# A change to a kernel

A Trainium2 kernel in raw Bass. Each change is traced through the code before it is run; then its result is given, and at the end why.

## The inputs

From the reference program:

~~~python
kernel_name = 'mk_flamingo_gated_d2_seqx_r8_1cd242'
~~~

The reference program's inputs, by name, type and shape:

~~~text
x: float32 [32, 128, 128]
ctx_1024: float32 [32, 77, 128]
g_xattn: float32 [2]
g_ffn: float32 [2]
L0_xattn_wq: float32 [128, 1024]
L0_xattn_wk: float32 [128, 1024]
L0_xattn_wv: float32 [128, 1024]
L0_xattn_wo: float32 [1024, 128]
L0_xattn_bo: float32 [128]
L0_xattn_w1: float32 [128, 512]
L0_xattn_b1: float32 [512]
L0_xattn_w2: float32 [512, 128]
L0_xattn_b2: float32 [128]
L0_xattn_ln1_g: float32 [128]
L0_xattn_ln1_b: float32 [128]
L0_xattn_ln2_g: float32 [128]
L0_xattn_ln2_b: float32 [128]
L0_ffn_gate_w: float32 [64, 128]
L0_ffn_gate_bias: float32 [64]
L0_ffn_Wg: float32 [64, 88, 128]
L0_ffn_Wu: float32 [64, 88, 128]
L0_ffn_Wd: float32 [64, 128, 88]
L0_ffn_Sg: float32 [176, 128]
L0_ffn_Su: float32 [176, 128]
L0_ffn_Sd: float32 [128, 176]
L1_xattn_Wq: float32 [32, 128]
L1_xattn_bq: float32 [32]
L1_xattn_Wk: float32 [32, 128]
L1_xattn_bk: float32 [32]
L1_xattn_Wv: float32 [128, 128]
L1_xattn_bv: float32 [128]
L1_ffn_scale: float32 [128]
L1_ffn_gate_w: float32 [16, 128]
L1_ffn_gate_b: float32 [16]
L1_ffn_mlp1_w: float32 [16, 256, 128]
L1_ffn_mlp1_b: float32 [16, 256]
L1_ffn_mlp2_w: float32 [16, 128, 128]
L1_ffn_mlp2_b: float32 [16, 128]
~~~

## The kernel

This version passes the check below. Parts that the changes do not touch are left out, as marked.

~~~python
import math
from contextlib import ExitStack
import numpy as np
import concourse.bass as bass
from concourse import mybir
F32 = mybir.dt.float32
BF16 = mybir.dt.bfloat16
I32 = mybir.dt.int32
U32 = mybir.dt.uint32
ALU = mybir.AluOpType
ACT = mybir.ActivationFunctionType
AX_X = mybir.AxisListType.X
P = 128
D = 128
B = 32
NC_CTX = 77
H, DH = 16, 64
MLP = 512
E, NG, EI = 64, 8, 88
# ... lines 20 to 23 left out
CHUNKS = 2
TC = B // CHUNKS
G = 4
GC = TC // G
# ... lines 28 to 30 left out
GONE = -1e30
# ... lines 32 to 34 left out
R_LN1G, R_LN1B, R_BO, R_B2, R_BV, R_GBIAS, R_GB1, R_END = 0, 128, 256, 384, 512, 640, 704, 720
C_ID, C_UP, C_STEP, C_SLOT, C_HOT = 0, 128, 256, 272, 274
class Steps:
# ... lines 38 to 44 left out
    def step(self, ins):
        self.done(ins)
        self.wait()
    def loop(self, lo, hi, body, per):
        start = self.base + self.k
        with self.eng.Fori(lo, hi) as i:
            self.base, self.k = (i - lo) * per + start, 0
            body(i)
            assert self.k == per, self.k
        self.base, self.k = start + (hi - lo) * per, 0
def build(nc, a):
    one = lambda i: bass.ds(i, 1)
    ctx = ExitStack()
    with ctx:
        def sb(name, shape, dt=F32):
            return ctx.enter_context(nc.sbuf_tensor("sb_" + name, shape, dt))
        def sem(name):
            return ctx.enter_context(nc.semaphore(name))
        X = sb("X", [P, B, D])
        Yf = sb("Y", [P, B * D])
        Y = Yf[:, :].rearrange("p (b d) -> p b d", b=B)
        XR = sb("XR", [P, TC, D])
        WGU = sb("WGU", [P, E, 1 + 2 * EI])
        RW_ = sb("RW", [P, E * D])
        WD = RW_[0:EI, :].rearrange("p (e d) -> p e d", e=E)
        CTX = RW_[0:NC_CTX, 0:B * D].rearrange("p (b d) -> p b d", b=B)
        WVT = RW_[0:DH, B * D:B * D + H * D].rearrange("p (h d) -> p h d", h=H)
        WO = RW_[0:DH, B * D + H * D:B * D + 2 * H * D].rearrange("p (h d) -> p h d", h=H)
        AW = sb("AW", [P, 4096])
        WQ, WK = AW[:, 0:1024], AW[:, 1024:2048]
        WH = AW[:, 2048:4096].rearrange("p (h d) -> p h d", h=H)
        A1 = sb("A1", [P, 7 * 1024])
        RT5 = sb("RT5", [P, 5 * 1024])
        W1 = sb("W1", [P, MLP])
        W2 = sb("W2", [P, MLP])
        VEC = sb("VEC", [P, V_END])
        ROWS = sb("ROWS", [P, R_END])
        CON = sb("CON", [P, C_HOT])
        TG = sb("TG", [P, 4])
        GWT = sb("GWT", [P, E])
        SGW = sb("SGW", [P, 4, EI])
        SDW = sb("SDW", [EI, 2, D])
# ... lines 87 to 93 stand in the diff
        ZT = sb("ZT", [P, G * D])
        BS = sb("BS", [P, TC, 6])
        ST = sb("ST", [P, 7, TC])
        BSX = sb("BSX", [P, 2, TC, 6])
        STX = sb("STX", [P, 3, 2, TC])
        STW = sb("STW", [P, 4, 2, TC])
        N2 = sb("N2", [P, 2 * H])
        RN = sb("RN", [P, 2 * H])
        NT = sb("NT", [P, 4, E])
        PAUSE = sb("PAUSE", [P, 1])
        NSC = sb("NSC", [P, B])
        PS = ctx.enter_context(nc.psum_tensor("PS", [P, 8, 512], F32))
# ... lines 106 to 113 left out
        XT4 = [A1[:, 512 * i:512 * (i + 1)] for i in range(GC)]
# ... lines 115 to 117 left out
        RS, RC, RA, RB, RK = (RT5[:, 1024 * i:1024 * (i + 1)] for i in range(5))
# ... lines 119 to 130 left out
        RBC = RW_[:, :].rearrange("p (e n) -> p e n", e=E1)
# ... lines 132 to 160 left out
        ld_c, ld_w, ld_m, ld_r, ld_wgu, ld_wd, ld_l = (sem(n) for n in (
            "ld_const", "ld_attn", "ld_mlp", "ld_route", "ld_wgu", "ld_wd", "ld_layer2"))
        zeroed = sem("zeroed")
        ld_x = [sem(f"ld_tokens{i}") for i in range(CHUNKS)]
        ld_first, ld_wh, ld_rows = sem("ld_first_tokens"), sem("ld_wv_wo"), sem("ld_rows")
        dstep, astep = sem("dve_step"), sem("act_step")
        gates, wh_mm, wh_ok = sem("gates"), sem("wh_mm"), sem("wh_ok")
# ... lines 168 to 172 left out
        m_z, m_t, m_te, m_h, m_he, m_o, m_x = (sem("mlp_" + n) for n in (
            "z", "zT", "zT_out", "h", "gelu", "o", "x"))
        r_z, r_t, r_te, r_l, r_gu, r_si, r_h, r_o, r_oe, r_x = (sem("rt_" + n) for n in (
            "z", "zT", "zT_out", "logit", "gu", "silu_u", "h", "o", "o_out", "x"))
        t_s, t_sel, t_rank, t_rout, t_te, t_ted, t_ter, t_rw = (sem("tab_" + n) for n in (
# ... lines 178 to 196 left out
        def bank(n, k=1, p0=0, p1=P):
            return PS[p0:p1, n:n + k, :].rearrange("p a n -> p (a n)")
# ... lines 199 to 205 left out
        ZBANK, LBANK = (0, 6), (7, 5)
        NGR = B // G
        NIT = NGR * E1
        def t3(x, n=G):
            return x.rearrange("p (t e) -> p t e", t=n)
# ... lines 211 to 235 left out
        def layer2_act(act):
            def xT(a):
                act.wait_ge(n_t, a + 1)
                nc.scalar.activation(XTL, bank(abank(a)), ACT.Copy).then_inc(n_te, 1)
            def ctxT(a):
                act.wait_ge(n_ct, a + 1)
                nc.scalar.activation(CT, bank(7)[:, 0:G * NC_CTX], ACT.Copy).then_inc(n_cte, 1)
# ... lines 243 to 261 left out
            def sums(f):
                act.wait_ge(l_y, f * E1 + (E1 + 2))
                nc.scalar.activation(AT, bank(4 + f % 2), ACT.Copy).then_inc(n_acce, 1)
# ... lines 265 to 273 left out
            def wT(r):
                act.wait_ge(n_rt, r + 1)
                nc.scalar.activation(rtf(r), bank(rbank(r), 1, 0, E1), ACT.Copy).then_inc(n_rte, 1)
# ... lines 277 to 342 left out
        def layer2_dve(dve, S, bn, stats, add_rows, add_to_x):
            v = nc.vector
            mean, rstd, both = (ST[:, i, :] for i in range(3))
            def z(a):
                if a:
                    dve.wait_ge(n_t, a)
                for t in range(G):
                    i = a % GC * G + t
                    ins = v.tensor_scalar(ZT[:, t * D:(t + 1) * D], X[:, a * G + t, :], mean[:, one(i)],
                                          rstd[:, one(i)], ALU.subtract, ALU.mult)
                ins.then_inc(n_z, 1)
            def values(a):
                dve.wait_ge(n_kv, a + 1)
                v.tensor_tensor(VP, t3(bank(7, 1, 0, NC_CTX)),
                                ROWS[0:NC_CTX, R_BV:R_BV + D].unsqueeze(1).to_broadcast([NC_CTX, G, D]),
                                ALU.add).then_inc(n_vpe, 1)
            def sigmoid(a):
                dve.wait_ge(n_se, a + 1)
                v.tensor_scalar(ZS, ZS, 0.5, 0.5, ALU.mult, ALU.add).then_inc(n_sh, 1)
            def x(a):
                dve.wait_ge(n_o, a + 1)
                v.scalar_tensor_tensor(X[:, tiles(a), :], t3(bank(7)), TG[:, 2:3], X[:, tiles(a), :], ALU.mult,
                                       ALU.add).then_inc(n_x, 1)
                dve.wait_ge(n_x, a + 1)
                bn(X, BS, ([a % GC * G + t for t in range(G)], [a * G + t for t in range(G)]))
# ... lines 368 to 373 left out
            def affine(a):
# ... lines 375 to 377 left out
                v.tensor_scalar(t1, t1, 1.0, None, ALU.add).then_inc(n_aff, 1)
            def gate(r):
# ... lines 380 to 387 left out
                v.tensor_scalar(gd, gd, -1.0, None, ALU.add).then_inc(n_d, 1)
            def chosen(r):
                gl, go, gm = gate_rows(r)
# ... lines 391 to 395 left out
            def softmax(r):
                _, ga, gb, sel = gate_flat(r)
# ... lines 398 to 404 left out
                v.tensor_tensor(t3(ga), t3(ga), sm.unsqueeze(2).to_broadcast([P, G, E1]), ALU.mult).then_inc(n_r, 1)
            def last(f):
                dve.wait_ge(n_f, f + 1)
                dve.wait_ge(n_xa, f + 1)
                v.scalar_tensor_tensor(X[:, tiles(f), :], t3(bank(spare(f + 1))), TG[:, 3:4], X[:, tiles(f), :], ALU.mult,
                                       ALU.add).then_inc(l_fin, 1)
            def weighted(k):
# ... lines 412 to 417 left out
                if k == 2:
                    dve.wait_ge(e_y, CHUNKS * SS)
                if k == 3:
                    dve.wait_ge(e_st[0], 16 * CHUNKS * SS // 2)
                v.scalar_tensor_tensor(SX[k % 4], SG[k % 2], (LIMIT + 1.0) / ALPHA, weights,
                                       ALU.mult, ALU.mult).then_inc(l_sx, 1)
# ... lines 424 to 450 left out
            def stream():
# ... lines 452 to 454 left out
                v.tensor_scalar(CAP[:, 0:E1], VEC[:, V_BM1:V_BM1 + E1], -1.0, LIMIT, ALU.mult, ALU.add).then_inc(l_cap, 1)
# ... lines 456 to 503 left out
        def layer2_pe(pe):
            mm = nc.tensor.matmul
# ... lines 506 to 522 left out
            def q(a):
                pe.wait_ge(n_te, a + 1)
                mm(bank(abank(a), 1, 0, QK), WQT, XTL, start=True, stop=True).then_inc(n_q, 1)
            def k(a):
                pe.wait_ge(n_cte, a + 1)
                mm(bank(7, 1, 0, QK)[:, 0:G * NC_CTX], WKT, CT, start=True, stop=True).then_inc(n_k, 1)
# ... lines 529 to 573 left out
            def up(j):
                if j >= 2:
                    pe.wait_ge(l_hm, j - 1)
                mm(bank(j % 4), W1E[:, j % E1, :], tt(j // E1), start=True, stop=True).then_inc(l_h, 1)
            def down(k):
# ... lines 579 to 585 left out
                mm(bank(4 + g % 2), W2E[:, e, :], SX[k % 4], start=False, stop=(e == E1 - 1)).then_inc(l_y, 1)
# ... lines 587 to 610 left out
            def stream():
                pe.wait_ge(e_hte, CHUNKS * SS)
                pe.sem_inc(l_y, 2)
                for p in range(NGR + 1):
                    a, r, f = p + 2, p + 1, p - 1
                    has_a, has_r, has_f = a < NGR, r < NGR, f >= 0
                    for e in range(E1):
# ... lines 618 to 624 left out
                        if e == 1 and has_a:
                            if p == 0:
                                pe.wait_ge(e_ye, CHUNKS * SS)
# ... lines 628 to 644 left out
                        if e == 12 and has_r:
                            wT(r)
            return early, stream
        @block.sync
        def _(sp):
            sp.dma_start(X[:, 0:G, :], a["x"][:, 0:G, :]).then_inc(ld_first, 16)
# ... lines 651 to 663 stand in the diff
                sp.dma_start(CTX[:, lo:hi, :], a["ctx"][:, lo:hi, :]).then_inc(ld_x[c], 16)
            sp.dma_start(W1[:], a["w1"]).then_inc(ld_m, 16)
            sp.dma_start(W2[:], a["w2"]).then_inc(ld_m, 16)
            sp.dma_start(GWT[:], a["gwT"]).then_inc(ld_r, 16)
            sp.dma_start(SGW[:, :, :], a["sgu"]).then_inc(ld_r, 16)
            sp.dma_start(SDW[:, :, :], a["sd"]).then_inc(ld_r, 16)
            sp.wait_ge(cbf, 1)
            for c in range(CHUNKS):
                z = ZERO.unsqueeze(1).to_broadcast([P, SLOTS, D])
# ... lines 673 to 682 left out
            def routing(g, part):
# ... lines 684 to 687 left out
                elif part:
                    sp.wait_ge(e_y, CHUNKS * SS)
                dst = RBC[:, 4 * part:4 * part + 4, :] if g + part else RB0
                src = rt_d[g:g + 1, 4 * part:4 * part + 4, :].rearrange("g e n -> g (e n)").to_broadcast([P, 4 * G * P])
                sp.dma_start(dst.rearrange("p e n -> p (e n)"), src).then_inc(l_rb[part], 16)
            def rows_of(t, step):
                return t[bass.ds(step * (G * P), G * P), :].rearrange("(p t) n -> p t n", p=P)
            for c in range(CHUNKS):
# ... lines 696 to 716 left out
                for q in range(SS // 4 - 1):
                    four(q)
                    if c == 0:
                        if q == 2:
                            sp.wait_ge(t_rw, CHUNKS)
                            for dst, name in ((WQT, "wqT1"), (WKT, "wkT1"), (WVT1, "wvT1"), (GW1, "gw1"), (B2E, "b2e")):
                                sp.dma_start(dst, a[name]).then_inc(ld_l, 16)
                        if q >= 3:
                            dst, name = (W1E, "w1e") if q % 2 else (W2E, "w2e")
                            part = slice((q - 3) // 2 * 4, (q - 3) // 2 * 4 + 4)
                            sp.dma_start(dst[:, part, :], a[name][:, part, :]).then_inc(ld_l, 16)
# ... lines 728 to 737 left out
            for p in range(NGR + 1):
# ... lines 739 to 742 left out
                if p >= 1:
                    sp.wait_ge(l_fin, p)
                    sp.dma_start(a["out"][:, tiles(p - 1), :], X[:, tiles(p - 1), :]).then_inc(l_out, 16)
# ... lines 746 to 751 left out
        def _(pool):
            def shared(c):
                for g in range(c * GC, (c + 1) * GC):
                    sil, h = SIL[g % 2], SHH[g % 2]
                    for n in range(2):
                        pool.wait_ge(r_si, g * 2 + (n + 1))
                        nc.gpsimd.tensor_tensor(h[:, n, :], sil[:, n, :], h[:, n, :], ALU.mult).then_inc(r_h, 1)
                    pool.wait_ge(r_oe, g + 1)
                    xg = X[:, g * G:(g + 1) * G, :]
                    nc.gpsimd.tensor_tensor(xg, SHO[g % 2].rearrange("p (t d) -> p t d", t=G), xg, ALU.add).then_inc(r_x, 1)
            def scatter(c):
                pool.wait_ge(t_rw, c + 1)
                pool.wait_ge(zeroed, 16 * CHUNKS)
                lo, _ = chunk_tiles(c)
                for t in range(TC):
# ... lines 767 to 773 left out
                    for k in range(TOPK):
                        pool.indirect_dma_start(
                            out=xs[c], in_=XR[:, t, :], in_offset=None,
                            out_offset=bass.IndirectOffsetOnAxis(ap=POS[:, b * TOPK + k:b * TOPK + k + 1], axis=0),
                        ).then_inc(p_sc[t % 2], 16)
            def gather(c):
                lo, hi = chunk_tiles(c)
                for i in range(2):
                    pool.wait_ge(e_st[i], 16 * (SS // 2) * (c + 1))
                for b in range(lo, hi):
# ... lines 784 to 791 left out
            for c in range(CHUNKS):
                shared(c)
                scatter(c)
            for c in range(CHUNKS):
                gather(c)
        @block.scalar
        def _(act):
            S = Steps(astep, act)
# ... lines 800 to 808 stand in the diff
                    act.wait_ge(a_t, b + 1)
                    nc.scalar.activation(QNT, PS[:, 0, 0:P], ACT.Identity,
                                         bias=VEC[:, V_LN1B:V_LN1B + 1], scale=VEC[:, V_LN1G:V_LN1G + 1])
                    nc.scalar.activation(KNT, PS[:, 0, P:P + NC_CTX], ACT.Identity,
                                         bias=VEC[:, V_LN1B:V_LN1B + 1],
# ... lines 814 to 820 left out
                def roots(b, j):
                    act.wait_ge(a_n2, b * 2 + (1 + j))
                    h = slice(j * H, (j + 1) * H)
                    nc.scalar.activation(RN[:, h], N2[:, h], ACT.Sqrt).then_inc(a_rt, 1)
                def out2(ready, done, dst, b):
                    act.wait_ge(ready, b + 1)
                    nc.scalar.activation(dst, bank(5, 2), ACT.Copy).then_inc(done, 1)
                def g_out(b, j):
                    act.wait_ge(a_g, b * 2 + (1 + j))
                    nc.scalar.activation(GB[:, 512 * j:512 * (j + 1)], bank(5 + j), ACT.Copy).then_inc(a_ge, 1)
                if c:
                    act.wait_ge(r_x, c * GC)
                qk_in(lo)
# ... lines 834 to 840 stand in the diff
                    q_sq(b + 1)
                    out2(a_p, a_pe, PB, b)
                    roots(b + 1, 0)
                    k_sq(b + 1)
                    g_out(b, 0)
                    g_out(b, 1)
                    roots(b + 1, 1)
                out2(a_qt, a_qte, QT, hi - 1)
                out2(a_p, a_pe, PB, hi - 1)
                g_out(hi - 1, 0)
                g_out(hi - 1, 1)
            def mlp(c):
                lo, hi = c * GC, (c + 1) * GC
# ... lines 854 to 864 left out
                with act.Fori(lo, hi - 1) as g:
                    z_out(g + 1)
                    gelu(g + 1)
            def route(c):
                lo = c * GC
                def z_out(i):
                    act.wait_ge(r_t, lo + i + 1)
                    nc.scalar.activation(XT4[i], bank(ZBANK[i % 2]), ACT.Copy).then_inc(r_te, 1)
                def scores(i):
                    act.wait_ge(r_l, lo + i + 1)
                    nc.scalar.activation(RS[:, 256 * i:256 * (i + 1)], bank(LBANK[i % 2])[:, 0:G * E],
                                         ACT.Sigmoid).then_inc(t_s, 1)
                def silus(i):
# ... lines 878 to 881 left out
                    for n in range(2):
                        act.wait_ge(r_gu, g * 2 + (n + 1))
                        nc.scalar.activation(SIL[g % 2][:, n, :], bank(1 + 2 * n, 1, 0, EI), ACT.Silu)
                        nc.scalar.activation(SHH[g % 2][:, n, :], bank(2 + 2 * n, 1, 0, EI), ACT.Copy).then_inc(r_si, 1)
# ... lines 886 to 891 left out
                def ranks(i):
                    act.wait_ge(t_rank, c * NRK + i + 1)
                    nc.scalar.activation(RA[:, 256 * i:256 * (i + 1)], bank(ZBANK[i % 2])[:, 0:G * E],
                                         ACT.Copy).then_inc(t_rout, 1)
# ... lines 896 to 900 left out
                scores(2)
                z_out(3)
                scores(3)
                silus(0)
                silus(1)
# ... lines 906 to 914 stand in the diff
                ranks(3)
                act.wait_ge(t_rank, (c + 1) * NRK)
                nc.scalar.activation(NT[:, 1, :], bank(7)[:, 0:E], ACT.Copy).then_inc(t_rout, 1)
            def experts(c):
                o = c * SS
                def x_out(i):
                    act.wait_ge(e_t, o + i + 1)
                    nc.scalar.activation(EXT, bank(0), ACT.Copy).then_inc(e_te, 1)
# ... lines 923 to 926 left out
                def hT_out(i, u):
                    act.wait_ge(e_ht, o + i + 2)
                    nc.scalar.activation(EHT[u], bank(5, 1, 0, EI), ACT.Copy).then_inc(e_hte, 1)
                def y_out(i, u, first=False):
                    act.wait_ge(e_y, o + i + 1)
                    if not first:
                        act.wait_ge(e_st[u], i * 8 + (16 * (o // 2) - 8 * u))
                    nc.scalar.activation(YB[u][:, :, :].rearrange("p t n -> p (t n)"), bank(6),
                                         ACT.Copy).then_inc(e_ye, 1)
# ... lines 936 to 941 left out
                def body(i, r, first=False):
                    x_out(i + 2)
                    silu(i + 1, (r + 1) % 2)
                    hT_out(i, r % 2)
                    y_out(i - 1, (r - 1) % 2, first)
                body(1, 1, c == 0)
                body(2, 2, c == 0)
# ... lines 949 to 970 left out
        def _(dve):
# ... lines 972 to 978 left out
            dve.sem_inc(m_x, 1)
# ... lines 980 to 1013 left out
            mean, rstd = ST[:, 0, :], ST[:, 1, :]
# ... lines 1015 to 1021 left out
            def stats_of(tiles):
                for t in range(tiles.start, tiles.stop):
                    ins = input_stats(t, t)
                S.done(ins)
            def attention_stats(tiles):
                S.wait()
                norms(BSX[:, :, tiles, :], STX[:, 0, :, tiles], STX[:, 1:3, :, tiles], STW[:, :, :, tiles], True)
            def attention(c):
                lo, hi = chunk_tiles(c)
                meanx, rstdx, bothx = (STX[:, i, 0, :] for i in range(3))
                meanc, rstdc = (STX[k, i, 1, :] for i in range(2))
                def z(b):
                    i = b - lo
                    v.tensor_scalar(ZT[:, 0:D], X[:, b, :], meanx[:, one(i)], bothx[:, one(i)], ALU.subtract, ALU.mult)
                    v.tensor_scalar(ZC, CTX[:, b, :], meanc[:, one(i)], rstdc[:, one(i)],
                                    ALU.subtract, ALU.mult).then_inc(a_z, 1)
# ... lines 1038 to 1042 left out
                def residual(b):
                    i = b - lo
                    S.step(v.tensor_scalar(Y[:, b, :], X[:, b, :], meanx[:, one(i)], rstdx[:, one(i)],
                                           ALU.subtract, ALU.mult))
                    S.done(v.tensor_tensor(Y[:, b, :], Y[:, b, :], ROWS[:, R_BO:R_BO + D], ALU.add))
                def vn(b):
                    i = b - lo
                    S.step(v.tensor_scalar(VN, CTX[:, b, :], meanc[:, one(i)], rstdc[:, one(i)],
                                           ALU.subtract, ALU.mult))
                    S.step(v.tensor_tensor(VN, VN, ROWS[k, R_LN1G:R_LN1G + D], ALU.mult))
                    v.tensor_tensor(VN, VN, ROWS[k, R_LN1B:R_LN1B + D], ALU.add).then_inc(a_vn, 1)
                def normalise(b, j, n, squares, src, dst, done):
                    h = slice(j * H, (j + 1) * H)
                    dve.wait_ge(a_sq, b * 2 + (1 + j))
                    v.tensor_reduce(N2[0:n, h], squares.rearrange("p (h d) -> p h d", h=H), AX_X,
                                    ALU.add).then_inc(a_n2, 1)
# ... lines 1059 to 1061 left out
                    v.tensor_tensor(dst.rearrange("p (h d) -> p h d", h=H), src.rearrange("p (h d) -> p h d", h=H),
                                    RN[0:n, h].unsqueeze(2).to_broadcast([n, H, DH]), ALU.mult).then_inc(done, 1)
                def queries(b):
                    normalise(b, 0, P, SQQ, bank(1, 2), QN, a_qn)
                def keys(b):
                    normalise(b, 1, NC_CTX, SQK[k, :], bank(3, 2, 0, NC_CTX), KN[k, :], a_kn)
                def y(b):
                    dve.wait_ge(a_o, b + 1)
                    v.tensor_tensor(Y[:, b, :], bank(7)[:, 0:D], Y[:, b, :], ALU.add).then_inc(a_y, 1)
                    dve.wait_ge(a_y, b + 2)
# ... lines 1072 to 1080 stand in the diff
                    chosen_scores(c - 1)
                    slot_counts(c - 1)
                    slot_table(c - 1)
                    positions()
                    eight_positions()
                    rows_of_positions(c - 1)
# ... lines 1087 to 1089 left out
                def body(b, last=False):
                    if not last:
                        next_z(b + 2)
                    if c + 1 < CHUNKS:
                        next_stats(b)
                    residual(b)
                    queries(b + 1)
                    dve.wait_ge(a_p, b + 1)
                    vn(b + 1)
                    keys(b + 1)
                    if last:
# ... lines 1101 to 1109 stand in the diff
                y(hi - 1)
            def mlp(c):
                lo, hi = c * GC, (c + 1) * GC
                def z(g):
                    for t in range(G):
                        i = (g - lo) * G + t
                        ins = v.tensor_scalar(ZT[:, t * D:(t + 1) * D], Y[:, g * G + t, :], mean[:, one(i)],
                                              rstd[:, one(i)], ALU.subtract, ALU.mult)
                    ins.then_inc(m_z, 1)
                def x(g):
                    dve.wait_ge(m_o, g + 1)
                    tiles = bass.ds(g * G, G)
                    tmp = TMP.rearrange("p (t d) -> p t d", t=G)
                    S.step(v.tensor_tensor(tmp, bank(5).rearrange("p (t d) -> p t d", t=G), Y[:, tiles, :], ALU.add))
                    S.step(v.tensor_tensor(tmp, tmp, ROWS[:, R_B2:R_B2 + D].unsqueeze(1).to_broadcast([P, G, D]),
                                           ALU.add))
                    v.scalar_tensor_tensor(X[:, tiles, :], tmp, TG[:, 0:1], X[:, tiles, :], ALU.mult,
                                           ALU.add).then_inc(m_x, 1)
                    dve.wait_ge(m_x, g + 2)
                    bn(X, BS, ([(g - lo) * G + t for t in range(G)], [g * G + t for t in range(G)]))
# ... lines 1130 to 1132 left out
                tile_stats(slice(TC - 2, TC))
                if c + 1 < CHUNKS:
                    attention_stats(slice(0, TC))
                def body(g):
                    dve.wait_ge(m_t, g + 2)
                    z(g + 2)
                    x(g)
                S.loop(lo, hi - 2, body, 3)
# ... lines 1141 to 1220 stand in the diff
                S.step(v.tensor_tensor(t16(RS), t16(RS), SELB[:, :, :], ALU.mult))
                S.step(v.tensor_reduce(sm, t16(RS), AX_X, ALU.add))
                S.step(v.tensor_scalar(sm, sm, 1e-20, None, ALU.add))
                S.step(v.reciprocal(sm, sm))
                S.done(v.tensor_scalar(NSC[:, c * TC:(c + 1) * TC], sm, 2.5, TG[:, 1:2], ALU.mult, ALU.mult))
            nt, end, base = (NT[:, i, :] for i in range(3))
            def slot_counts(c):
                dve.wait_ge(t_rout, (c + 1) * NRK)
                S.wait()
                sh = [P, E, TC]
                big = RS.rearrange("p (e j) -> p e j", e=E)
                S.step(v.tensor_tensor(big, end.unsqueeze(2).to_broadcast(sh),
                                       CON[:, C_STEP:C_STEP + TC].unsqueeze(1).to_broadcast(sh), ALU.is_gt))
                S.done(v.tensor_reduce(nt, big, AX_X, ALU.add))
            def slot_table(c):
                S.wait()
                S.step(v.tensor_tensor_scan(end, NT[:, 3, :], nt, 0.0, ALU.mult, ALU.add))
                S.step(v.tensor_tensor(base, end, nt, ALU.subtract))
                S.done(v.tensor_scalar(base, base, -float(P), BIG, ALU.mult, ALU.add))
                n = SLOTS // 2
                for j in range(2):
                    w = RS[0:n, 64 * j:64 * j + 64]
                    S.done(v.tensor_scalar(w, end[0:n], CON[0:n, C_SLOT + j:C_SLOT + j + 1], None, ALU.is_le))
                S.wait()
                S.step(v.tensor_reduce(NT[0:n, 0, 0:2], RS[0:n, 0:128].rearrange("p (j e) -> p j e", j=2), AX_X, ALU.add))
                v.tensor_scalar(TE[0:n, c, :], NT[0:n, 0, 0:2], E - 1.0, None, ALU.min).then_inc(t_te, 1)
            def positions():
                S.wait()
                S.step(v.tensor_tensor(t16(RA), base.unsqueeze(1).to_broadcast([P, TC, E]), t16(RA), ALU.subtract))
                S.done(v.tensor_tensor(t16(RA), t16(RA), SELB[:, :, :], ALU.mult))
            def eight_positions():
                S.wait()
                for t in range(TC):
                    ins = v.max(t16(RK[:, 0:TC * 8])[:, t, :], t16(RA)[:, t, :])
# ... lines 1255 to 1272 left out
            def add_to_x(b, lo):
                S.wait()
                v.scalar_tensor_tensor(X[:, b, :], RED, NSC[:, one(b)], X[:, b, :], ALU.mult, ALU.add).then_inc(l_red, 1)
                dve.wait_ge(l_red, b + 1)
                bn(X, BS, ([b - lo], [b]))
            def experts(c):
# ... lines 1279 to 1299 left out
                def body(i, r):
                    h(i + 1, (r + 1) % 4)
                if c:
                    dve.wait_ge(r_x, CHUNKS * GC)
                    start = (c - 1) * TC
                    for i in range(SS - 1):
                        body(i, i % 4)
# ... lines 1307 to 1312 left out
                else:
                    def four(q):
                        for r in range(4):
                            body(q * 4 + r, r)
                    S.loop(0, SS // 4 - 1, four, 3 * 4)
                    for i in range(SS - 4, SS - 1):
                        body(i, i % 4)
            dve.wait_ge(ld_first, 32)
            stats_of(slice(0, G))
            attention_stats(slice(0, G))
            dve.wait_ge(ld_c, 32)
            v.tensor_copy(UPB[:], CON[:, C_UP:C_UP + P]).then_inc(cbf, 1)
            dve.wait_ge(gates, 1)
            for c in range(CHUNKS):
                attention(c)
                mlp(c)
                route(c)
            dve.sem_inc(e_h, 1)
            early, stream = layer2_dve(dve, S, bn, tile_stats, add_rows, add_to_x)
            for c in range(CHUNKS):
                experts(c)
            stream()
        @block.tensor
        def _(pe):
# ... lines 1337 to 1349 stand in the diff
                    pe.wait_ge(a_z, b + 1)
                    nc.tensor.transpose(PS[:, 0, 0:P], ZT[:, 0:D], ID)
                    nc.tensor.transpose(PS[:, 0, P:P + NC_CTX], ZC, ID[0:NC_CTX, 0:NC_CTX]).then_inc(a_t, 1)
                def q(b):
                    pe.wait_ge(a_qk, b + 1)
                    for j in range(2):
                        ins = mm(PS[:, 1 + j, :], QNT, WQ[:, 512 * j:512 * (j + 1)], start=True, stop=True)
                    ins.then_inc(a_q, 1)
                def k(b):
                    for j in range(2):
                        ins = mm(PS[0:NC_CTX, 3 + j, :], KNT, WK[:, 512 * j:512 * (j + 1)], start=True, stop=True)
# ... lines 1361 to 1366 left out
                def p(b):
# ... lines 1368 to 1370 left out
                    for j in range(2):
                        ins = mm(PS[:, 5 + j, :], VN, KN[0:NC_CTX, 512 * j:512 * (j + 1)], start=True, stop=True)
                    ins.then_inc(a_p, 1)
                def g(b):
                    pe.wait_ge(a_pe, b + 1)
                    for h in range(H):
                        r = DH * (h % 2)
                        ins = mm(PS[r:r + DH, 5 + h // 8, (h // 2 % 4) * D:(h // 2 % 4 + 1) * D],
# ... lines 1379 to 1381 left out
                def o(b):
                    pe.wait_ge(a_y, b + 1)
                    for j in range(8):
                        if j % 4 == 0:
                            pe.wait_ge(a_ge, b * 2 + (1 + j // 4))
                        ins = mm(PS[:, 7, 0:D], QT[:, j * P:(j + 1) * P], GB[:, j * D:(j + 1) * D],
                                 start=(j == 0), stop=(j == 7))
                    ins.then_inc(a_o, 1)
                T(lo)
                if c == 0:
# ... lines 1392 to 1397 stand in the diff
                    q(b + 1)
                    p(b)
                    k(b + 1)
                    g(b)
                    o(b)
                qT(hi - 1)
                p(hi - 1)
                g(hi - 1)
                o(hi - 1)
            def transposes(ready, done, g):
                pe.wait_ge(ready, g + 1)
                for t in range(G):
                    ins = nc.tensor.transpose(PS[:, 0, t * P:(t + 1) * P], ZT[:, t * D:(t + 1) * D], ID)
                ins.then_inc(done, 1)
            def mlp(c):
                lo, hi = c * GC, (c + 1) * GC
                def up(g):
                    pe.wait_ge(m_te, g + 1)
                    for n in range(4):
                        mm(bank(1 + n), W1[:, n * P:(n + 1) * P], XT, start=True, stop=True).then_inc(m_h, 1)
                def down(g):
                    pe.wait_ge(m_x, g + 1)
                    pe.wait_ge(m_he, g * 4 + 4)
                    for t in range(G):
                        for n in range(4):
                            ins = mm(PS[:, 5, t * D:(t + 1) * D], HT[:, n, t * P:(t + 1) * P],
# ... lines 1424 to 1427 left out
                with pe.Fori(lo, hi - 1) as g:
# ... lines 1429 to 1431 left out
                down(hi - 1)
            def route(c):
                lo, hi = c * GC, (c + 1) * GC
                flat = lambda x: x[:, :, :].rearrange("p t e -> p (t e)")
                def zT(i):
                    pe.wait_ge(r_z, lo + i + 1)
                    if i >= 2:
                        pe.wait_ge(r_te, lo + i - 1)
                    for t in range(G):
                        ins = nc.tensor.transpose(PS[:, ZBANK[i % 2], t * P:(t + 1) * P], XR[:, i * G + t, :], ID)
                    ins.then_inc(r_t, 1)
                def logits(i):
                    pe.wait_ge(r_te, lo + i + 1)
                    if i >= 2:
                        pe.wait_ge(t_s, lo + i - 1)
                    for t in range(G):
                        ins = mm(PS[:, LBANK[i % 2], t * E:(t + 1) * E], XT4[i][:, t * P:(t + 1) * P], GWT[:],
                                 start=True, stop=True)
                    ins.then_inc(r_l, 1)
                def up(i):
                    for n in range(4):
                        if n % 2 == 0 and i:
                            pe.wait_ge(r_si, (lo + i) * 2 + (n // 2 - 1))
                        ins = mm(bank(1 + n, 1, 0, EI), SGW[:, n, :], XT4[i], start=True, stop=True)
                        if n % 2:
                            ins.then_inc(r_gu, 1)
                def down(i):
# ... lines 1459 to 1462 left out
                    else:
                        pe.wait_ge(t_s, hi)
                    for t in range(G):
                        for n in range(2):
                            ins = mm(PS[:, 5, t * D:(t + 1) * D], SHH[g % 2][:, n, t * P:(t + 1) * P], SDW[:, n, :],
# ... lines 1468 to 1480 stand in the diff
                zT(2)
                logits(1)
                logits(2)
                up(0)
                zT(3)
                logits(3)
                up(1)
# ... lines 1488 to 1502 stand in the diff
                pe.wait_ge(t_ter, 16 * (c + 1))
                def T(i, r):
                    pe.wait_ge(e_ld[r], i * 4 + (4 * o + 16 - 4 * r))
                    for t in range(G):
                        ins = nc.tensor.transpose(PS[:, 0, t * P:(t + 1) * P], XB[r][:, t, :], ID)
                    ins.then_inc(e_t, 1)
                def gu(i, r):
                    e = slot_experts(pe, c, i)
                    pe.wait_ge(e_te, o + i + 1)
                    for t in range(G):
                        ins = mm(gu_bank[r % 2][:, t, 0:1 + 2 * EI], EXT[:, t * P:(t + 1) * P], WGU[:, e[t], :],
                                 start=True, stop=True)
                    ins.then_inc(e_gu, 1)
                def hT(i):
# ... lines 1517 to 1519 left out
                    for t in range(G):
                        ins = nc.tensor.transpose(PS[0:EI, 5, t * P:(t + 1) * P], EH[:, t, :], ID)
                    ins.then_inc(e_ht, 1)
                def down(i, u):
# ... lines 1524 to 1527 left out
                    for t in range(G):
                        ins = mm(PS[:, 6, t * D:(t + 1) * D], EHT[u][:, t * P:(t + 1) * P], WD[:, e[t], :],
# ... lines 1530 to 1537 left out
                def body(i, r):
                    gu(i + 1, (r + 1) % 4)
                    T(i + 2, (r + 2) % 4)
                    hT(i)
                    down(i - 1, (r - 1) % 2)
# ... lines 1543 to 1573 left out
def kernel(**inputs):
# ... lines 1575 to 1578 left out
    rows = lambda *names: [np.broadcast_to(v.reshape(1, -1), (P, v.size)) for v in names]
# ... lines 1580 to 1629 left out
~~~

## The check

Each version is built for the chip and then run in the instruction-level simulator with its race detector on. The run must end, and the outputs must be finite and agree with the reference within bounds. A version can fail by a data race, a semaphore race, a deadlock, NaN or inf, wrong values, a read of memory that it has not written, or a refusal by the build. The simulator fills memory that was never written with NaN and refuses most reads of bytes that still belong to an earlier tile.

## Change 1, to the kernel above

~~~diff
--- before.py
+++ after.py
@@ -87,7 +87,7 @@
         UPB = sb("UPB", [P, P], BF16)
         ONB = sb("ONB", [P, P], BF16)
         SELB = sb("SELB", [P, TC, E], BF16)
-        CSB = sb("CSB", [P, TC, E], BF16)
+        CSB = sb("CSB", [P, GC + 1, E], BF16)
         POS = sb("POS", [P, B * TOPK], U32)
         TE = sb("TE", [P, CHUNKS, 2], I32)
         TER = sb("TER", [1, CHUNKS * SLOTS], I32)
@@ -651,13 +651,13 @@
             sp.dma_start(CTX[:, 0:G, :], a["ctx"][:, 0:G, :]).then_inc(ld_first, 16)
             for dst, name in ((CON, "con"), (VEC, "vec")):
                 sp.dma_start(dst[:], a[name]).then_inc(ld_c, 16)
+            sp.dma_start(WQ, a["wq"]).then_inc(ld_w, 16)
+            sp.dma_start(WK, a["wk"]).then_inc(ld_w, 16)
             sp.dma_start(WVT, a["wvT"]).then_inc(ld_wh, 16)
             sp.dma_start(WO, a["wo"]).then_inc(ld_wh, 16)
-            sp.dma_start(WQ, a["wq"]).then_inc(ld_w, 16)
+            sp.dma_start(ROWS[:], a["rows"]).then_inc(ld_rows, 16)
             sp.dma_start(X[:, G:TC, :], a["x"][:, G:TC, :]).then_inc(ld_x[0], 16)
             sp.dma_start(CTX[:, G:TC, :], a["ctx"][:, G:TC, :]).then_inc(ld_x[0], 16)
-            sp.dma_start(WK, a["wk"]).then_inc(ld_w, 16)
-            sp.dma_start(ROWS[:], a["rows"]).then_inc(ld_rows, 16)
             for c in range(1, CHUNKS):
                 lo, hi = chunk_tiles(c)
                 sp.dma_start(X[:, lo:hi, :], a["x"][:, lo:hi, :]).then_inc(ld_x[c], 16)
@@ -800,9 +800,6 @@
             early, stream = layer2_act(act)
             act.wait_ge(ld_c, 32)
             nc.scalar.activation(TG[:], VEC[:, V_GATES:V_GATES + 4], ACT.Tanh).then_inc(gates, 1)
-            for i in range(4):
-                act.wait_ge(wh_mm, i + 1)
-                nc.scalar.activation(AW[:, 2048 + 512 * i:2560 + 512 * i], bank(1 + i), ACT.Copy).then_inc(wh_ok, 1)
             def attention(c):
                 lo, hi = chunk_tiles(c)
                 def qk_in(b):
@@ -834,7 +831,15 @@
                 q_sq(lo)
                 roots(lo, 0)
                 k_sq(lo)
-                roots(lo, 1)
+                if c == 0:
+                    for i in range(4):
+                        if i == 2:
+                            roots(lo, 1)
+                        act.wait_ge(wh_mm, i + 1)
+                        nc.scalar.activation(AW[:, 2048 + 512 * i:2560 + 512 * i], bank(5 + i % 3),
+                                             ACT.Copy).then_inc(wh_ok, 1)
+                else:
+                    roots(lo, 1)
                 with act.Fori(lo, hi - 1) as b:
                     qk_in(b + 1)
                     out2(a_qt, a_qte, QT, b)
@@ -906,9 +911,9 @@
                 out(0)
                 silus(2)
                 out(1)
-                ranks(0)
                 silus(3)
                 out(2)
+                ranks(0)
                 ranks(1)
                 out(3)
                 ranks(2)
@@ -1072,9 +1077,6 @@
                     bn(Y, BS, ([b - lo], [b]))
                 z(lo)
                 if c == 0:
-                    dve.wait_ge(ld_x[0], 32)
-                    stats_of(slice(G, TC))
-                    attention_stats(slice(G, TC))
                     dve.wait_ge(ld_rows, 16)
                 vn(lo)
                 if c:
@@ -1101,9 +1103,22 @@
                         residual(b + 1)
                         tile_stats(slice(0, TC - 2))
                     y(b)
+                first = lo
+                if c == 0:
+                    dve.wait_ge(ld_x[0], 32)
+                    stats_of(slice(G, 2 * G))
+                    attention_stats(slice(G, 2 * G))
                 if c + 1 < CHUNKS:
                     dve.wait_ge(ld_x[c + 1], 32)
-                S.loop(lo, hi - 2, body, 10 if c + 1 < CHUNKS else 9)
+                if c == 0:
+                    for t in (2, 3):
+                        body(first)
+                        stats_of(slice(t * G, (t + 1) * G))
+                        first += 1
+                    body(first)
+                    attention_stats(slice(2 * G, TC))
+                    first += 1
+                S.loop(first, hi - 2, body, 10 if c + 1 < CHUNKS else 9)
                 body(hi - 2, True)
                 if c + 1 < CHUNKS:
                     next_stats(hi - 1)
@@ -1141,80 +1156,81 @@
                 x(hi - 2)
                 dve.wait_ge(m_z, hi)
                 tile_stats(slice(0, TC - G))
-                x(hi - 1)
-            def route(c):
-                lo, hi = c * GC, (c + 1) * GC
                 if c:
                     for i in range(2):
                         dve.wait_ge(p_sc[i], 16 * TOPK * (TC // 2) * c)
                 else:
                     dve.wait_ge(zeroed, 16 * CHUNKS)
-                def z(i):
-                    for t in range(i * G, (i + 1) * G):
-                        ins = v.tensor_scalar(XR[:, t, :], X[:, c * TC + t, :], mean[:, one(t)],
-                                              rstd[:, one(t)], ALU.subtract, ALU.mult)
-                    ins.then_inc(r_z, 1)
-                z(0)
-                z(1)
-                z(2)
+                for i in range(GC - 1):
+                    routed_z(c, i)
+                x(hi - 1)
+            def routed_z(c, i):
+                for t in range(i * G, (i + 1) * G):
+                    ins = v.tensor_scalar(XR[:, t, :], X[:, c * TC + t, :], mean[:, one(t)],
+                                          rstd[:, one(t)], ALU.subtract, ALU.mult)
+                ins.then_inc(r_z, 1)
+            def route(c):
                 tile_stats(slice(TC - G, TC))
-                z(3)
-                for i in range(GC):
-                    choose(c, i)
-            def choose(c, i):
-                t3 = lambda x: x.rearrange("p (t e) -> p t e", t=G)
-                rs, rc, ra = (x[:, 256 * i:256 * (i + 1)] for x in (RS, RC, RA))
-                C = t3(rc)
-                dve.wait_ge(t_s, c * GC + i + 1)
-                S.step(v.tensor_tensor(C, t3(rs), ROWS[:, R_GBIAS:R_GBIAS + E].unsqueeze(1).to_broadcast([P, G, E]),
+                routed_z(c, GC - 1)
+                for h in range(GC // 2):
+                    choose(c, h)
+            def choose(c, h):
+                n = 2 * G
+                t8 = lambda x: x.rearrange("p (t e) -> p t e", t=n)
+                rs, rc, ra = (x[:, n * E * h:n * E * (h + 1)] for x in (RS, RC, RA))
+                C = t8(rc)
+                dve.wait_ge(t_s, c * GC + 2 * h + 2)
+                S.step(v.tensor_tensor(C, t8(rs), ROWS[:, R_GBIAS:R_GBIAS + E].unsqueeze(1).to_broadcast([P, n, E]),
                                        ALU.add))
-                N = G * NG
+                N = n * NG
                 c8 = rc.rearrange("p (n w) -> p n w", w=8)
-                hi0, lo0 = (RB[:, 128 * k:128 * (k + 1)].rearrange("p (n w) -> p n w", w=4) for k in range(2))
-                hi1, lo1, m1 = (RB[:, 256 + 64 * k:320 + 64 * k].rearrange("p (n w) -> p n w", w=2) for k in range(3))
+                hi0, lo0 = (RB[:, 256 * k:256 * (k + 1)].rearrange("p (n w) -> p n w", w=4) for k in range(2))
+                hi1, lo1, m1 = (RB[:, 512 + 128 * k:640 + 128 * k].rearrange("p (n w) -> p n w", w=2) for k in range(3))
                 S.done(v.tensor_tensor(hi0, c8[:, :, 0:4], c8[:, :, 4:8], ALU.max))
                 S.step(v.tensor_tensor(lo0, c8[:, :, 0:4], c8[:, :, 4:8], ALU.min))
                 S.done(v.tensor_tensor(hi1, hi0[:, :, 0:2], hi0[:, :, 2:4], ALU.max))
                 S.done(v.tensor_tensor(m1, hi0[:, :, 0:2], hi0[:, :, 2:4], ALU.min))
                 S.step(v.tensor_tensor(lo1, lo0[:, :, 0:2], lo0[:, :, 2:4], ALU.max))
                 S.step(v.tensor_tensor(lo1, lo1, m1, ALU.max))
-                g12, gout = (RK[:, 48 * k:48 * (k + 1)].rearrange("p (t g) -> p t g", t=G) for k in range(2))
-                g8, gl, gm = (RK[:, 96 + 32 * k:128 + 32 * k] for k in range(3))
-                pair = lambda x, k: x[:, :, k].rearrange("p (t g) -> p t g", t=G)
-                gl3, gm3, g83 = (x.rearrange("p (t g) -> p t g", t=G) for x in (gl, gm, g8))
+                g12, gout = (RK[:, 96 * k:96 * (k + 1)].rearrange("p (t g) -> p t g", t=n) for k in range(2))
+                g8, gl, gm = (RK[:, 192 + 64 * k:256 + 64 * k] for k in range(3))
+                pair = lambda x, k: x[:, :, k].rearrange("p (t g) -> p t g", t=n)
+                gl3, gm3, g83 = (x.rearrange("p (t g) -> p t g", t=n) for x in (gl, gm, g8))
                 S.done(v.memset(g12[:, :, NG:NG + TOPG], GONE))
                 S.done(v.tensor_tensor(g12[:, :, 0:NG], pair(hi1, 0), pair(hi1, 1), ALU.max))
                 S.done(v.tensor_tensor(gm3, pair(hi1, 0), pair(hi1, 1), ALU.min))
                 S.step(v.tensor_tensor(gl3, pair(lo1, 0), pair(lo1, 1), ALU.max))
                 S.step(v.tensor_tensor(gl, gl, gm, ALU.max))
                 S.step(v.tensor_tensor(g12[:, :, 0:NG], g12[:, :, 0:NG], gl3, ALU.add))
-                for t in range(G):
+                for t in range(n):
                     ins = v.max(g83[:, t, :], g12[:, t, 0:NG])
                 S.step(ins)
                 S.step(v.memset(g83[:, :, TOPG:NG], GONE))
-                for t in range(G):
+                for t in range(n):
                     ins = v.match_replace(gout[:, t, :], g83[:, t, :], g12[:, t, :], 2 * GONE)
                 S.step(ins)
                 S.step(v.tensor_scalar(gl3, gout[:, :, 0:NG], 2 * GONE, None, ALU.is_equal))
                 S.step(v.tensor_tensor(c8, c8, gl.unsqueeze(2).to_broadcast([P, N, 8]), ALU.mult))
-                m8 = RK[:, 192:192 + G * 8].rearrange("p (t k) -> p t k", t=G)
-                A = t3(ra)
-                for t in range(G):
+                m8 = RK[:, 384:384 + n * 8].rearrange("p (t k) -> p t k", t=n)
+                A = t8(ra)
+                for t in range(n):
                     ins = v.max(m8[:, t, :], C[:, t, :])
                 S.step(ins)
-                for t in range(G):
+                for t in range(n):
                     ins = v.match_replace(A[:, t, :], m8[:, t, :], C[:, t, :], GONE)
                 S.step(ins)
-                S.step(v.tensor_scalar(SELB[:, i * G:(i + 1) * G, :], A, GONE, None, ALU.is_equal))
-                for t in range(i * G, (i + 1) * G):
-                    if t == 0:
-                        S.step(v.memset(CSB[:, 0, :], 0.0))
-                        continue
-                    ins = v.tensor_tensor(CSB[:, t, :], CSB[:, t - 1, :], SELB[:, t - 1, :], ALU.add)
-                    if t % G < G - 1:
-                        S.step(ins)
-                ins.then_inc(t_sel, 1)
-                dve.wait_ge(t_sel, c * GC + i + 1)
+                S.step(v.tensor_scalar(SELB[:, h * n:(h + 1) * n, :], A, GONE, None, ALU.is_equal))
+                sel = SELB[:, h * n:(h + 1) * n, :].rearrange("p (g t) e -> p g t e", g=2)
+                two = RB[:, 0:4 * E].rearrange("p (g t e) -> p g t e", g=2, t=2)
+                one_ = RB[:, 256:256 + 2 * E].rearrange("p (g e) -> p g e", g=2)
+                S.step(v.tensor_tensor(two, sel[:, :, 0:2, :], sel[:, :, 2:4, :], ALU.add))
+                S.step(v.tensor_tensor(one_, two[:, :, 0, :], two[:, :, 1, :], ALU.add))
+                if h == 0:
+                    S.step(v.tensor_copy(CSB[:, 1, :], one_[:, 0, :]))
+                else:
+                    S.step(v.tensor_tensor(CSB[:, 2 * h + 1, :], CSB[:, 2 * h, :], one_[:, 0, :], ALU.add))
+                v.tensor_tensor(CSB[:, 2 * h + 2, :], CSB[:, 2 * h + 1, :], one_[:, 1, :], ALU.add).then_inc(t_sel, 1)
+                dve.wait_ge(t_sel, c * (GC // 2) + h + 1)
             t16 = lambda x: x.rearrange("p (t e) -> p t e", t=TC)
             def chosen_scores(c):
                 sm = RK[:, 512:512 + TC]
@@ -1337,13 +1353,6 @@
             mm = nc.tensor.matmul
             early, stream = layer2_pe(pe)
             pe.wait_ge(ld_c, 32)
-            pe.wait_ge(ld_wh, 32)
-            for i in range(4):
-                for j in range(4):
-                    h = 4 * i + j
-                    ins = mm(PS[:, 1 + i, j * D:(j + 1) * D], WVT[:, h, :], WO[:, h, :], start=True, stop=True)
-                ins.then_inc(wh_mm, 1)
-            pe.wait_ge(wh_ok, 4)
             def attention(c):
                 lo, hi = chunk_tiles(c)
                 def T(b):
@@ -1392,6 +1401,17 @@
                     pe.wait_ge(ld_w, 32)
                 q(lo)
                 k(lo)
+                if c == 0:
+                    pe.wait_ge(ld_wh, 32)
+                    for i in range(4):
+                        if i == 3:
+                            pe.wait_ge(wh_ok, 1)
+                        for j in range(4):
+                            h = 4 * i + j
+                            ins = mm(PS[:, 5 + i % 3, j * D:(j + 1) * D], WVT[:, h, :], WO[:, h, :], start=True,
+                                     stop=True)
+                        ins.then_inc(wh_mm, 1)
+                    pe.wait_ge(wh_ok, 4)
                 with pe.Fori(lo, hi - 1) as b:
                     T(b + 1)
                     qT(b)
@@ -1468,13 +1488,18 @@
                                      start=(n == 0), stop=(n == 1))
                     ins.then_inc(r_o, 1)
                 def ranks(i):
-                    pe.wait_ge(t_sel, lo + i + 1)
+                    pe.wait_ge(t_sel, c * (GC // 2) + i // 2 + 1)
                     if i >= 2:
                         pe.wait_ge(t_rout, c * NRK + i - 1)
-                    sel, cum = (flat(x)[:, 256 * i:256 * (i + 1)] for x in (SELB, CSB))
-                    dst = bank(ZBANK[i % 2])[:, 0:G * E]
-                    mm(dst, UPB[:], sel, start=True, stop=False)
-                    mm(dst, ONB[:], cum, start=False, stop=True).then_inc(t_rank, 1)
+                    dst = PS[:, ZBANK[i % 2], 0:G * E]
+                    mm(dst, UPB[:], flat(SELB)[:, G * E * i:G * E * (i + 1)], start=True, stop=False)
+                    if i:
+                        mm(t3(dst), ONB[:], CSB[:, i:i + 1, :].to_broadcast([P, G, E]), start=False, stop=False)
+                    for t in range(1, G):
+                        ins = mm(t3(dst)[:, t:G, :], ONB[:],
+                                 SELB[:, i * G + t - 1:i * G + t, :].to_broadcast([P, G - t, E]), start=False,
+                                 stop=(t == G - 1))
+                    ins.then_inc(t_rank, 1)
                 zT(0)
                 zT(1)
                 logits(0)
@@ -1488,15 +1513,14 @@
                 down(0)
                 up(2)
                 down(1)
-                ranks(0)
                 up(3)
                 down(2)
+                ranks(0)
                 ranks(1)
                 down(3)
                 ranks(2)
                 ranks(3)
-                mm(PS[:, 7, 0:E], ONB[:], SELB[:, TC - 1, :], start=True, stop=False)
-                mm(PS[:, 7, 0:E], ONB[:], CSB[:, TC - 1, :], start=False, stop=True).then_inc(t_rank, 1)
+                mm(PS[:, 7, 0:E], ONB[:], CSB[:, GC, :], start=True, stop=True).then_inc(t_rank, 1)
                 pe.wait_ge(t_rout, (c + 1) * NRK)
             def experts(c):
                 o = c * SS
~~~

### Trace

1. Hunks in order:
   - CSB shrinks to [P, GC+1=5, E].
   - SP reorders the loads on ld_w, ld_wh, ld_rows, ld_x[0].
   - ACT and PE move the four WH products from banks 1-4 before attention to banks 5,6,7,5 inside attention(0) (wh_mm, wh_ok).
   - ACT and PE move ranks(0) later.
   - DVE splits the input statistics of tiles 4-15 over three unrolled bodies (BSX, STX, dstep).
   - DVE moves three routed z passes (XR, r_z, with the p_sc and zeroed waits) ahead of x(hi - 1).
   - choose handles 8 tiles (RS, RC, RA, RB, RK, SELB, CSB, t_sel).
   - PE ranks builds prefix sums from broadcast operands in banks 0 and 6, with the total in bank 7.

2. Loads. Each semaphore keeps its full count: ld_w 32, ld_wh 32, ld_rows 16, ld_x[0] 32. WVT and WO take RW_ columns 4096-8191 and CTX takes 0-4095, so the order is free.

3. WH products. PE issues q(0) and k(0) into banks 1-4, waits for ld_wh, then fills 5, 6, 7. Before i = 3 reuses bank 5 it has `pe.wait_ge(wh_ok, 1)`, which is ACT's copy out of bank 5. `pe.wait_ge(wh_ok, 4)` precedes the loop, so later uses of banks 5-7 and the reads of WH follow the copies. Can roots(lo, 1) at i == 2 block? It waits for a_n2 >= 2, from keys(0), which waits for a_sq 2 from k_sq(0), already issued by ACT. The three lines around keys(lo) are left out. The printed waits show no cycle.

4. Input statistics, c = 0. Tiles 0-3 are done at the start and 4-7 before the loop, behind ld_x[0]. Body 0 makes z(2), body 1 z(3), body 2 z(4). Raw statistics for 8-11 and 12-15 are made after bodies 0 and 1, and `attention_stats(slice(2 * G, TC))` follows body 2. The loop starts at 3 with z(5), and z(8) comes in body 6. Does next_stats overwrite raw slots not yet used? Its body is left out. If it uses slot b - lo, bodies 0-2 touch slots 0-2, which were consumed earlier. S.loop starts from base + k, so the extra steps are counted, and per stays 10. Body 13 makes z(15). Nothing fails here.

5. choose sizes. n = 8, N = 64. hi0 and lo0 take RB 0-511, and hi1, lo1, m1 take 512-895. g12 and gout are 8 x 12 = 96 each (the old 48 was 4 x 12). g8, gl, gm take RK 192-383, m8 384-447, and sm starts at 512. `two` is 256 wide over the dead hi0, and one_ is 128 wide over the dead lo0. t_s is waited to c*4+2 and c*4+4, so both groups of RS are present.

6. CSB values. h = 0 writes CSB[1] as the sum of group 0 and CSB[2] as that plus group 1. h = 1 writes CSB[3] and CSB[4]. Slot 0 is never written, and `if i:` keeps it unread. Counts up to 16 are exact in bf16. In ranks, tile t' receives UPB·sel, ONB·CSB[i], and SELB of the tiles before it inside the group. For t' = 3, t = 1, 2, 3 add tiles 0, 1, 2. The opening matmul has start=True over all 256 columns, so the later ones accumulate. This matches the old exclusive prefix. The last matmul with stop covers only one tile, but the Trainium skill's PSUM page states that last_mm has no observable effect on hardware.

7. t_sel now reaches 2 per chunk. ranks(0) and (1) wait for c*2+1, ranks(2) and (3) for c*2+2. ACT's ranks(0) and (1) write RA 0-511, which choose(c, 0) finished before t_sel. choose(c, 1) uses RA 512-1023. t_rank and t_rout still get five increments. PE and ACT moved ranks(0) to matching places.

8. Moved z passes: do the statistics arrive in time? In the passing code `tile_stats(slice(TC - G, TC))` was followed directly by z(3), which read its result, so its hidden body must end with a wait. It also starts with one, because it followed x(hi - 2)'s bn directly. XR is guarded: the p_sc waits moved along with the passes, and so did the zeroed wait.

9. What did the old place of z order besides XR? Before, every r_z increment followed x(hi - 1). That call waits for m_o >= hi and reads `bank(5)` in its first `S.step(v.tensor_tensor(tmp, bank(5)...` before any r_z. Now r_z reaches lo+1, lo+2, lo+3 before x(hi - 1) is issued.

10. PE after down(hi - 1) of the MLP runs zT(0), zT(1), logits(0), zT(2), logits(1). LBANK = (7, 5), so logits(1) writes `PS[:, LBANK[1], ...]`, bank 5, columns 0-255. Its waits:
    - `pe.wait_ge(r_te, lo + i + 1)`, that is lo+2.
    - The t_s wait applies only for i >= 2.
    - zT(2) before it waits for r_z lo+3 and r_te lo+1.
    
    For c = 0 these are r_z 3 and r_te 2. All are met by the routed z passes and ACT's z_out copies.

11. Is there another edge from the read of bank 5 to logits(1)? PE's MLP down(g) waits for m_x >= g+1. With the initial sem_inc of 1, down(3) requires x(2), not x(3). r_te comes from ACT z_out, which waits only for r_t. The `pe.wait_ge(t_s, hi)` sits in down, which comes after logits. The printed PE sequence holds no m_x wait between mlp and route. m_o orders down(3) before x(3), which is the other direction. So x(3)'s read of bank 5 and logits(1)'s write have no order.

12. Timing makes the overlap plausible as well. DVE issues x(3)'s 512-column PSUM read right after the z pass whose r_z frees zT(2), and logits(1) comes just four transposes later. The PSUM page says TensorE writing a bank and quadrant that VectorE reads is a collision. Even without overlap in time, the bytes in columns 0-255 are shared and unordered. The same holds in chunk 1, with m_x 8 missing.

13. Bank 7, written by logits(0), was last read by attention's y, which the MLP waits already cover. Banks 0 and 6 are not read by x(3). The conflict is confined to bank 5.

14. Weighing: the choose and ranks rewrite holds arithmetically, and the WH move is fenced by wh_ok. The missing edge of steps 9-11 is present on every schedule, first met at the end of mlp(0). Wrong values would only follow from it. The forecast is a data race on PSUM bank 5 between DVE's x(hi - 1) and PE's logits(1).

Verdict before the run: it fails with a data race (chance of passing: 7 in 100).

### Result

The version failed with a data race.

~~~text
PsumBankConflict: PSUM bank conflict (core 0): PE WRITE(PS) and the earlier DVE READ(PS) both use PSUM bank 5, partitions 0-31, and nothing orders them: the earlier instruction is DVE instruction #541 and engine PE is only synchronized with DVE instructions through #540.
Prior Instruction I-4998 : DVE TensorTensor wait:S[mlp_o]>=4 out=[dt.float32@sb_A1_set+2560:[[7168, 128], [1, 512]]] in=[dt.float32@PS_set+2560:[[4096, 128], [1, 512]], dt.float32@sb_Y_set+1536:[[4096, 128], [1, 512]]] op=AluOpType.add  update:S[dve_step]++1
Current Instruction I-8809 :  PE Matmult wait:S[rt_zT_out]>=2 out=[dt.float32@PS_set+2560:[[4096, 128], [1, 64]]] in=[dt.float32@sb_GWT_set:[[64, 128], [1, 64]], dt.float32@sb_A1_set+512:[[7168, 128], [1, 128]]] start_tensor_calc=True stop_tensor_calc=True tile_size=(128, 128) tile_position=(0, 0) 
~~~

## Trying a fix

Steps 9 to 11 found this: DVE #541 is x(3)'s read of bank 5 (mlp_o >= 4), and the PE Matmult after rt_zT_out >= 2 is logits(1). PE knows DVE only through #540. The repair tried here orders logits(1) after x(hi - 1).

~~~diff
--- before.py
+++ after.py
@@ -1462,4 +1462,6 @@
                     ins.then_inc(r_t, 1)
                 def logits(i):
+                    if i == 1:
+                        pe.wait_ge(m_x, hi + 1)
                     pe.wait_ge(r_te, lo + i + 1)
                     if i >= 2:
~~~

m_x starts at 1 and x(hi - 1) raises it to hi + 1 after its bank 5 read and its last read of TMP, so logits(1) and everything PE issues later follow both, in either chunk. No cycle appears: x(hi - 1) needs only m_o, from a down issued earlier. No count changes. The remaining risk is a second fault in the rewritten ranks, the statistics or left-out lines, which this stop may have hidden. Chance of passing: 80 in 100.

The patched version passed the check.

The pass confirms that the `m_x` wait orders the chunk 0 pair; the patched version was not run on a chip. It cures the fault. What is given up is overlap of x(hi - 1) with logits(1) and with what PE issues after it, while zT(0) to zT(2) and logits(0) stay free. By the printed waits, placing x(hi - 1) before routed z pass 2 would also serve, because zT(2) waits for that pass; this was not run. "x(hi - 1) needs only m_o" omits the `zeroed` or `p_sc` waits now ahead of it on DVE.

## Why change 1 failed

The Trainium skill's page on PSUM gives the rule: a TensorE write and a VectorE read of one bank and quadrant at the same time raise `PSUM_COLLISION`, and reads can return wrong data. Before the change, every r_z followed x(hi - 1), and that order protected the bank. By that page, a chip run in which the two overlap ends with status 1004 and may hold wrong data; that was not run.

The trace in hindsight. The forecast was right. Steps 9 to 11 decided it and hold.

Step 12 is false in "with m_x 8 missing": down(7) already waits for m_x >= 8. x(7) raises it to 9, which is the missing value and equals `hi + 1` in chunk 1. Step 1 is loose in placing the statistics of tiles 4 to 7 in the unrolled bodies: they are made before them, as step 4 has it. Step 8 is false in its second "directly": `dve.wait_ge(m_z, hi)` stands between x(hi - 2) and tile_stats, although that wait does not cover x(hi - 2)'s bn.

The failing run settles that no left-out line orders the chunk 0 pair. The pass of the patched version also leaves no simulator objection to the statistics split, the WH move or the prefix sums, though no run tested these alone. Step 4 rested on the hidden body of next_stats, step 3 on hidden lines around keys(lo), and step 8 inferred waits inside tile_stats.

To carry over. When a producer's work is hoisted above its engine's last access to a PSUM bank, check whether its semaphore increment had also been ordering that access before another engine's next access to the bank.
